# A change to a kernel

A Trainium2 kernel in raw Bass. Each change is traced through the code before it is run; then its result is given, and at the end why.

## The inputs

From the reference program:

~~~python
kernel_name = 'mk_adaln_d1_jaxref_r8_9a4510'
~~~

The reference program's inputs, by name, type and shape:

~~~text
L0_attn_x: float32 [8, 512, 128]
L0_attn_norm_w: float32 [128]
L0_attn_Wq: float32 [64, 128]
L0_attn_Wk: float32 [64, 128]
L0_attn_Wv: float32 [64, 128]
L0_attn_wi_w: float32 [1, 128]
L0_attn_wi_b: float32 [1]
L0_attn_wf_w: float32 [1, 128]
L0_attn_wf_b: float32 [1]
L0_attn_Wo: float32 [64, 128]
L0_attn_bo: float32 [64]
L0_attn_Wout: float32 [128, 64]
L0_ffn_Wr: float32 [128, 8]
L0_ffn_br: float32 [8]
L0_ffn_W1: float32 [8, 128, 256]
L0_ffn_b1: float32 [8, 256]
L0_ffn_W2: float32 [8, 256, 128]
L0_ffn_b2: float32 [8, 128]
L0_c: float32 [8, 128]
L0_wmod: float32 [128, 768]
~~~

## The kernel

This version passes the check below. Parts that the changes do not touch are left out, as marked.

~~~python
import concourse.bass as bass
from concourse import mybir
from contextlib import ExitStack
def adaln_mlstm_moe_kernel(
    nc: bass.Bass,
    x_in: bass.AP,
    norm_w: bass.AP,
    Wq: bass.AP,
    Wk: bass.AP,
    Wv: bass.AP,
    wi_w: bass.AP,
    wi_b: bass.AP,
    wf_w: bass.AP,
    wf_b: bass.AP,
    Wo: bass.AP,
    bo: bass.AP,
    Wout: bass.AP,
    Wr: bass.AP,
    br: bass.AP,
    W1: bass.AP,
    b1: bass.AP,
    W2: bass.AP,
# ... lines 23 to 26 left out
):
# ... lines 28 to 30 left out
    ALU = mybir.AluOpType
    ACT = mybir.ActivationFunctionType
    P = 128
    B, T, D = x_in.shape
    DH = Wq.shape[0]
    E = Wr.shape[1]
    FF = W1.shape[2]
    NT = T // P
    NU = FF // P
    N = E * NU
    LAG = 3
    NMOD = wmod.shape[1] // D
    LN_EPS, RMS_EPS = 1e-5, 1e-6
    SCALE = float(DH) ** -0.5
    FAR = 1e30
    NZ = DH + 2
    NVO = NZ + DH
    NS = DH + 1
    LO, LO2 = 32, 64
    GK = P
    R_C, R_B1, R_WI, R_WF, R_NORM, R_END = 0, B, B + E * NU, B + E * NU + 1, B + E * NU + 2, B + E * NU + 3
    WIDTH = [T - P * j for j in range(NT)]
    START = [sum(WIDTH[:j]) for j in range(NT)]
    NW = sum(WIDTH)
    CONSTS = 8 + E
    POOL_STEPS = (1, 8, 9, 10, 11, 12, 13, 14, 15)
    BEFORE_LAST_STEPS = (1, 8, 12, 13, 15)
    LAST_STEPS = (1, 4, 6, 8, 10, 12)
    WIDE_FILL = {8: 1, 9: 1, 10: 1, 11: 1, 12: 1, 13: 2}
    CHUNKS = ((0, 1), (1, 2), (2, 4), (4, E))
    ctx = ExitStack()
    with ctx:
        def sb(name, shape, dt=fp32):
            return ctx.enter_context(nc.sbuf_tensor(name, shape, dt))
        def sem(name):
            return ctx.enter_context(nc.semaphore(name))
        ident = sb("ident", [P, P])
        ones = sb("ones", [P, P])
        warm = sb("warm", [P, P])
        tri = sb("tri", [P, P])
        far = sb("far", [P, P])
        mean_col = sb("mean_col", [P, 1])
        neg_row = sb("neg_row", [1, T])
        iota_e = sb("iota_e", [P, E])
        minus_half = sb("minus_half", [P, NT])
        mask_e = sb("mask_e", [P, N, E])
        small_rows = sb("small_rows", [R_END, D])
        qk_raw = sb("qk_raw", [2 * DH, D])
        vo_raw = sb("vo_raw", [2 * DH, D])
        wout_raw = sb("wout_raw", [D, DH])
        wmod_sb = sb("wmod_sb", [D, NMOD * D])
        w1_raw = sb("w1_raw", [D, E, FF])
        w2_raw = sb("w2_raw", [P, E, NU, D])
        b2_raw = sb("b2_raw", [GK, D])
        wr_sb = sb("wr_sb", [D, E])
        zb_bc = sb("zb_bc", [P, 2])
        bo_bc = sb("bo_bc", [P, DH])
        br_bc = sb("br_bc", [P, E])
        cols = sb("cols", [P, R_END])
        silu_c = sb("silu_c", [P, B])
        tanh_c = sb("tanh_c", [P, B])
        mods = sb("mods", [P, NMOD, B])
        sign_g = sb("sign_g", [P, 2, B])
        mag_g = sb("mag_g", [P, 2, B])
        wqk = sb("wqk", [D, 2 * DH])
        wvzo = sb("wvzo", [D, NVO])
        woutT = sb("woutT", [DH, D])
        diag_ga = sb("diag_ga", [P, B, D])
        wout_ga = sb("wout_ga", [DH, B, D])
        w1_hi = sb("w1_hi", [D, E, FF], fp32r)
        w1_lo = sb("w1_lo", [D, E, FF], fp32r)
        w2_hi = sb("w2_hi", [P, E, NU, D], fp32r)
        w2_lo = sb("w2_lo", [P, E, NU, D], fp32r)
        neg_b1 = sb("neg_b1", [P, N])
        b1_sel = sb("b1_sel", [P, N, LO2 + E])
        b2_parts3 = sb("b2_parts3", [GK, D], fp32r)
        x_all = sb("x_all", [P, B * T])
        h2_hi = sb("h2_hi", [D, 2 * T], fp32r)
        h2_lo = sb("h2_lo", [D, 2 * T], fp32r)
        gate_rows = sb("gate_rows", [LO2 + E, T])
        gateT = sb("gateT", [GK, 2 * T], fp32r)
        gate_bc = [sb(f"gate_bc{k}", [P, E, T]) for k in range(2)]
        gates_d = nc.dram_tensor("gates_d", [B, E * T], fp32).ap()
        stats = [sb(f"stats{k}", [P, NT, 6]) for k in range(2)]
        mv = [sb(f"mv{k}", [P, NT, 2]) for k in range(2)]
        var_eps = [sb(f"var_eps{k}", [P, NT]) for k in range(2)]
        rstd = [sb(f"rstd{k}", [P, NT]) for k in range(2)]
        xn = [sb(f"xn{k}", [P, NT, D]) for k in range(2)]
        hT = sb("hT", [D, T])
        h_ga = sb("h_ga", [D, T])
        sq = sb("sq", [D, T])
        ms_eps = sb("ms_eps", [P, NT])
        rms = sb("rms", [P, NT])
        rms2 = sb("rms2", [P, NT])
        rms_inv = sb("rms_inv", [P, NT])
        kk = sb("kk", [2 * DH, T], fp32r)
        qq = sb("qq", [2 * DH, T], fp32r)
        qz = sb("qz", [2 * DH, T], fp32r)
        zg = sb("zg", [P, NT, 2])
        zp = sb("zp", [P, NT - 1])
        vs = sb("vs", [P, NT, NS])
        zo = sb("zo", [P, NT, DH])
        th = sb("th", [P, NT, DH])
        a_col = sb("a_col", [P, NT])
        m_row = sb("m_row", [1, T])
        mb = sb("mb", [P, NT, P])
        ew = sb("ew", [P, NW])
        den = sb("den", [P, NT])
        rden = sb("rden", [P, NT])
        uh = sb("uh", [P, NT, DH])
        hh = sb("hh", [P, NT, DH])
        hhT = sb("hhT", [DH, T])
        h2T = sb("h2T", [D, T])
        lg = sb("lg", [P, NT, E])
        mx = sb("mx", [P, NT, 8])
        ix = sb("ix", [P, NT, 8], u32)
        top_d = sb("top_d", [P, NT])
        top_e2 = sb("top_e2", [P, NT])
        top_s = sb("top_s", [P, NT])
        top_g = sb("top_g", [P, 2, NT])
        gate_a = sb("gate_a", [P, NT, E])
        gate_b = sb("gate_b", [P, NT, E])
        gates = sb("gates", [P, NT, LO2 + LO])
        hg = [sb(f"hg{k}", [P, T]) for k in range(4)]
        hg_hi = [sb(f"hg_hi{k}", [P, T], fp32r) for k in range(4)]
        hg_lo = [sb(f"hg_lo{k}", [P, T], fp32r) for k in range(4)]
        y_sb = sb("y_sb", [D, T])
        bank = [ctx.enter_context(nc.psum_tensor(f"bank{k}", [P, 512], fp32)) for k in range(8)]
        up_bank, b2_bank = bank[0:4], bank[4]
        bA, bB, bC = bank[5], bank[6], bank[7]
        s_small = sem("s_small")
# ... lines 162 to 209 left out
        s_kqlo = sem("s_kqlo")
        s_qz = sem("s_qz")
        s_ms = sem("s_ms")
        s_mse = sem("s_mse")
        s_rms = sem("s_rms")
        s_rms2 = sem("s_rms2")
        s_vz = sem("s_vz")
        s_z = sem("s_z")
        s_zp = sem("s_zp")
        s_v = sem("s_v")
        s_zo = sem("s_zo")
        s_th = sem("s_th")
        s_F = sem("s_F")
        s_a = sem("s_a")
        s_aT = sem("s_aT")
        s_M = sem("s_M")
        s_Mb = sem("s_Mb")
        s_mask = sem("s_mask")
        s_E = sem("s_E")
        s_S = sem("s_S")
        s_P = sem("s_P")
        s_pv = sem("s_pv")
        s_den = sem("s_den")
        s_rd = sem("s_rd")
        s_hh = sem("s_hh")
        s_hhT = sem("s_hhT")
        s_hhc = sem("s_hhc")
        s_x1p = sem("s_x1p")
        s_x1 = sem("s_x1")
        s_x2T = sem("s_x2T")
        s_h2 = sem("s_h2")
        s_h2hi = sem("s_h2hi")
        s_h2lo = sem("s_h2lo")
        s_lgp = sem("s_lgp")
        s_lg = sem("s_lg")
        s_mx = sem("s_mx")
        s_ix = sem("s_ix")
        s_td = sem("s_td")
        s_te = sem("s_te")
        s_ts = sem("s_ts")
        s_g1 = sem("s_g1")
        s_g2 = sem("s_g2")
        s_gab2 = sem("s_gab2")
        s_gates = sem("s_gates")
        s_gT = sem("s_gT")
        s_grow = sem("s_grow")
        s_gfirstT = sem("s_gfirstT")
        s_gfirst = sem("s_gfirst")
        s_gst = sem("s_gst")
        s_gbc = [sem(f"s_gbc{k}") for k in range(len(CHUNKS))]
        s_ghi = sem("s_ghi")
        s_glo = sem("s_glo")
        s_up = sem("s_up")
        s_hg = sem("s_hg")
        s_hghi = sem("s_hghi")
        s_lo_dve = sem("s_lo_dve")
        s_lo_pool = sem("s_lo_pool")
        s_dn = sem("s_dn")
        s_ysb = sem("s_ysb")
        s_yT = sem("s_yT")
        s_o = sem("s_o")
        s_out = sem("s_out")
        def vzo(j, start, stop):
            o = j % 2 * NVO
            return (bA, bB)[j // 2][:, o + start:o + stop]
        def gate_bank(start):
            return bank[3] if start else bB
        def y_banks(b):
            return ((bB, 0, T // 2), (bA, T // 2, T)) if b == B - 1 else ((bank[4], 0, T),)
        FIRST_GATE_BANK = {0: bank[4], B - 1: bA}
        block = ctx.enter_context(nc.Block())
        x_v = x_in.rearrange("b (j p) d -> b p j d", p=P)
        out_v = out.rearrange("b (j p) d -> b p j d", p=P)
        def row(ap, b):
            return ap[:, bass.ds(b * T, T)]
        def row2(ap, b):
            return ap[:, b % 2 * T:(b % 2 + 1) * T]
        def bcast(ap, n):
            return ap.unsqueeze(2).to_broadcast([ap.shape[0], ap.shape[1], n])
        def wait_apart(eng, of, value):
            eng.wait_ge(of, value)
        def pool_steps(b):
            return LAST_STEPS if b == B - 1 else BEFORE_LAST_STEPS if b == B - 2 else POOL_STEPS
        def los(b, n, by_pool):
            whole = sum(1 for r in range(b) for m in range(N) if (m in pool_steps(r)) == by_pool)
            return whole + sum(1 for m in range(n + 1) if (m in pool_steps(b)) == by_pool)
        def last_turns(body):
            body(B - 3, True, True, False, lambda n: True)
            body(B - 2, True, False, False, lambda n: True)
            body(B - 1, False, False, False, lambda n: n < N)
        @block.sync
        def _(sp):
            def load_x(b, n, of):
                sp.dma_start(x_all[:, b * T:(b + n) * T].rearrange("p (j d) -> p j d", j=n * NT),
                             x_v[b:b + n].rearrange("b p j d -> p b j d").rearrange("p b j d -> p (b j) d")).then_inc(of, 16)
            sp.dma_start(small_rows[R_C:R_C + B, :], c_in).then_inc(s_small, 16)
            sp.dma_start(small_rows[R_B1:R_WI, :], b1.rearrange("e (u f) -> (e u) f", f=P)).then_inc(s_small, 16)
            sp.dma_start(small_rows[R_WI:R_WF, :], wi_w).then_inc(s_small, 16)
            load_x(0, 1, s_x0)
            sp.dma_start(wout_raw[:, :], Wout).then_inc(s_wqko, 16)
            sp.dma_start(wmod_sb[:, :], wmod).then_inc(s_wmod, 16)
            load_x(1, 1, s_x_row1)
            sp.dma_start(wr_sb[:, :], Wr).then_inc(s_bc, 16)
            sp.dma_start(zb_bc[:, 0:1], wi_b.partition_broadcast(P)).then_inc(s_bc, 16)
            sp.dma_start(zb_bc[:, 1:2], wf_b.partition_broadcast(P)).then_inc(s_bc, 16)
            sp.dma_start(bo_bc[:, :], bo.partition_broadcast(P)).then_inc(s_bc, 16)
            sp.dma_start(br_bc[:, :], br.partition_broadcast(P)).then_inc(s_bc, 16)
            sp.dma_start(w1_raw[:, :, :], W1.rearrange("e h f -> h e f")).then_inc(s_w1, 16)
            sp.dma_start(w2_raw[:, :, :, :].rearrange("f e u h -> f (e u) h"),
                         W2.rearrange("e (u f) h -> f (e u) h", f=P)).then_inc(s_w2, 16)
            sp.dma_start(b2_raw[0:E, :], b2).then_inc(s_b2, 16)
            sp.dma_start(b2_raw[LO:LO + E, :], b2).then_inc(s_b2, 16)
            sp.dma_start(b2_raw[LO2:LO2 + E, :], b2).then_inc(s_b2, 16)
            load_x(2, B - 2, s_x_rest)
            def gates_out(b):
                sp.wait_ge(s_grow, b + 1)
                sp.dma_start(gates_d[b].rearrange("(e t) -> e t", e=E), gate_rows[0:E, :]).then_inc(s_gst, 16)
                if b >= 2:
                    sp.wait_ge(s_hg, (b - 1) * N)
                sp.wait_ge(s_gst, 16 * (b + 1))
                for k, (lo, hi) in enumerate(CHUNKS):
                    if k == 0 and b in FIRST_GATE_BANK:
                        continue
                    sp.dma_start(gate_bc[b % 2][:, lo:hi, :].rearrange("p e t -> p (e t)"),
                                 gates_d[b, lo * T:hi * T].partition_broadcast(P)).then_inc(s_gbc[k], 16)
            gates_out(0)
            for b in range(B):
                if b + 1 < B:
                    gates_out(b + 1)
                halves = y_banks(b)
                for k, (bank_, c0, c1) in enumerate(halves):
                    sp.wait_ge(s_o, b + 1 + k)
                    sp.dma_start(out_v[b, :, c0 // P:c1 // P, :],
                                 row(x_all, b)[:, c0:c1].rearrange("p (j d) -> p j d", d=D)).then_inc(s_out, 16)
            sp.wait_ge(s_out, 16 * (B + 1))
        @block.gpsimd
        def _(pool):
            g = nc.gpsimd
            pool.dma_start(vo_raw[0:DH, :], Wv).then_inc(s_wvo, 16)
            pool.dma_start(vo_raw[DH:2 * DH, :], Wo).then_inc(s_wvo, 16)
            g.memset(ident[:, :], 0.0).then_inc(s_pool, 1)
            g.memset(tri[:, :], 1.0).then_inc(s_pool, 1)
            g.memset(far[:, :], 0.0).then_inc(s_pool, 1)
            g.memset(minus_half[:, :], -0.5).then_inc(s_const, 1)
            g.memset(qz[0:DH, :].bitcast(fp32), 0.0).then_inc(s_const, 1)
            pool.wait_ge(s_pool, 3)
            g.affine_select(out=ident[:, :], in_=ident[:, :], compare_op=ALU.not_equal, fill=1.0, base=0,
                            pattern=[[-1, P]], channel_multiplier=1).then_inc(s_const, 1)
            g.memset(ones[:, :], 1.0).then_inc(s_const, 1)
            g.memset(mean_col[:, :], 1.0 / D).then_inc(s_const, 1)
            g.memset(neg_row[:, :], -3e38).then_inc(s_const, 1)
            for e in range(E):
                g.memset(iota_e[:, e:e + 1], float(e)).then_inc(s_const, 1)
            g.affine_select(out=tri[:, :], in_=tri[:, :], compare_op=ALU.is_ge, fill=0.0, base=0,
                            pattern=[[1, P]], channel_multiplier=-1).then_inc(s_const, 1)
            g.affine_select(out=far[:, :], in_=far[:, :], compare_op=ALU.is_ge, fill=FAR, base=0,
                            pattern=[[1, P]], channel_multiplier=-1).then_inc(s_const, 1)
            pool.wait_ge(s_const, CONSTS)
            def norm(k, b, first=False):
                wait_apart(pool, s_mv[k], b + 1)
                g.tensor_scalar(var_eps[k][:, :], mv[k][:, :, 1], LN_EPS, None, ALU.add).then_inc(s_ve[k], 1)
                if k == 0 and not first:
                    wait_apart(pool, s_xT, b)
                g.tensor_tensor(xn[k][:, :, :], row(x_all, b).rearrange("p (j d) -> p j d", j=NT),
                                bcast(mv[k][:, :, 0], D), ALU.subtract).then_inc(s_xc[k], 1)
                pool.wait_ge(s_ve[k], b + 1)
                g.tensor_tensor(rstd[k][:, :], var_eps[k][:, :], minus_half[:, :], ALU.pow).then_inc(s_rs[k], 1)
                pool.wait_ge(s_xc[k], b + 1)
                wait_apart(pool, s_rs[k], b + 1)
                g.tensor_tensor(xn[k][:, :, :], xn[k][:, :, :], bcast(rstd[k][:, :], D), ALU.mult).then_inc(s_xn[k], 1)
            def body(b, end, start, ahead, live, opening=False):
                m1, m2 = b + 1, b + 2
                for t in range(LAG, N + LAG):
                    if t == 7 and end:
                        norm(1, m1)
                    if t == 8 and start:
                        pool.wait_ge(s_mse, m2 + 1)
                        g.tensor_tensor(rms[:, :], ms_eps[:, :], minus_half[:, :], ALU.pow).then_inc(s_rms, 1)
                    if t == (11 if opening else 9 if b == -2 else 5) and ahead:
                        norm(0, b + 3)
                    if t == 10 and end:
# ... lines 391 to 401 left out
            g.affine_select(out=mask_e[:, :, :], in_=mask_e[:, :, :], compare_op=ALU.not_equal, fill=1.0, base=0,
                            pattern=[[1, E], [0, NU], [-1, E]], channel_multiplier=0).then_inc(s_mask0, 1)
            body(-2, False, True, True, lambda n: False)
            body(-1, True, True, True, lambda n: n >= N, opening=True)
# ... lines 406 to 409 left out
        def _(act):
            a = nc.scalar
            act.dma_start(small_rows[R_WF:R_NORM, :], wf_w).then_inc(s_small, 16)
            act.dma_start(small_rows[R_NORM:R_END, :], norm_w.rearrange("(a n) -> a n", a=1)).then_inc(s_small, 16)
            act.dma_start(qk_raw[0:DH, :], Wq).then_inc(s_wqko, 16)
            act.dma_start(qk_raw[DH:2 * DH, :], Wk).then_inc(s_wqko, 16)
            act.wait_ge(s_cols, 1)
            a.activation(tanh_c[:, :], cols[:, R_C:R_C + B], ACT.Tanh, scale=0.5).then_inc(s_tanhc, 1)
            act.wait_ge(s_mods, 1)
            def weights(p, j):
                last = a.activation(ew[:, START[j]:START[j] + P], mb[:, j, :], ACT.Exp, bias=a_col[:, j:j + 1], scale=-1.0)
                if j < NT - 1:
                    last = a.activation(ew[:, START[j] + P:START[j] + WIDTH[j]], bB[:, P * (j + 1):T],
                                        ACT.Exp, bias=a_col[:, j:j + 1], scale=-1.0)
                last.then_inc(s_E, 1)
            def body(b, end, start, ahead, live, weights_hi=False, opening=False):
                m1, m2 = b + 1, b + 2
                for t in range(LAG, N + LAG):
                    if t == 10 and end:
                        a.activation(row2(h2_hi, m1), bC[:, :], ACT.Identity, bias=mods[:, 3, bass.ds(m1, 1)],
                                     scale=mods[:, 4, bass.ds(m1, 1)]).then_inc(s_h2hi, 1)
                    if t == 7 and start:
                        act.wait_ge(s_qk, m2 + 1)
                        a.activation(kk[DH:2 * DH, :], bB[DH:2 * DH, :], ACT.Copy)
                        a.activation(qq[0:DH, :], bB[0:DH, :], ACT.Copy).then_inc(s_qkT, 1)
                        act.wait_ge(s_qkT, m2 + 1)
                        a.activation(qz[DH:2 * DH, :], qq[0:DH, :], ACT.Copy).then_inc(s_qz, 1)
                    if live(t - 1):
                        k = (t - 1) % 4
                        act.wait_ge(s_hg, b * N + t)
                        a.activation(hg_hi[k][:, :], hg[k][:, :], ACT.Copy).then_inc(s_hghi, 1)
                    if t == N and (opening or b == B - 2):
                        act.wait_ge(s_gfirstT, sorted(FIRST_GATE_BANK).index(m1) + 1)
                        a.activation(gate_bc[m1 % 2][:, 0, :], FIRST_GATE_BANK[m1][:, :], ACT.Copy).then_inc(s_gfirst, 1)
                    if weights_hi and t == 7:
                        act.wait_ge(s_w1, 16)
                        a.activation(w1_hi[:, :, :], w1_raw[:, :, :], ACT.Copy).then_inc(s_whi, 1)
                        act.wait_ge(s_w2, 16)
                        a.activation(w2_hi[:, :, :, :], w2_raw[:, :, :, :], ACT.Copy).then_inc(s_whi, 1)
                    if t == 4 and end:
                        act.wait_ge(s_hhT, m1 + 1)
                        a.activation(hhT[:, :], bB[0:DH, :], ACT.Copy).then_inc(s_hhc, 1)
                    if t == 5 and start:
                        act.wait_ge(s_xT, m2 + 1)
                        a.activation(hT[:, :], bA[:, :], ACT.Identity, bias=mods[:, 0, bass.ds(m2, 1)],
                                     scale=mods[:, 1, bass.ds(m2, 1)]).then_inc(s_hT, 1)
                    if t == 6 and start:
                        a.activation(sq[:, :], bA[:, :], ACT.Square, bias=mods[:, 0, bass.ds(m2, 1)],
                                     scale=mods[:, 1, bass.ds(m2, 1)]).then_inc(s_sq, 1)
                    if t == 8 and start:
                        if m2 == 0:
                            act.wait_ge(s_dve0, 3)
                        a.activation(h_ga[:, :], hT[:, :], ACT.Copy, scale=mods[:, 2, bass.ds(m2, 1)]).then_inc(s_hga, 1)
                    if t == 9 and end:
                        act.wait_ge(s_x2T, m1 + 1)
                        a.activation(h2T[:, :], bC[:, :], ACT.Identity, bias=mods[:, 3, bass.ds(m1, 1)],
                                     scale=mods[:, 4, bass.ds(m1, 1)]).then_inc(s_h2, 1)
                    if t == 10 and start:
                        act.wait_ge(s_zo, m2 + 1)
                        a.activation(th[:, :, :], zo[:, :, :], ACT.Tanh, scale=0.5).then_inc(s_th, 1)
                    if t == 12 and end:
                        act.wait_ge(s_td, m1 + 1)
                        a.activation(top_e2[:, :], top_d[:, :], ACT.Exp).then_inc(s_te, 1)
                    if t == (N - 2 if start else N - 3) and end:
                        act.wait_ge(s_gT, m1 + 1)
                        if m1 >= 1:
                            act.wait_ge(s_gst, 16 * m1)
                            act.wait_ge(s_glo, m1)
                        a.activation(gate_rows[:, :], gate_bank(start)[0:LO2 + E, :], ACT.Copy).then_inc(s_grow, 1)
                    if start and t in (14, 15, 16):
                        if t == 14:
                            act.wait_ge(s_mask, m2 + 1)
                        if t == 16:
                            weights(m2, 3)
                        weights(m2, t - 14)
                    if t == (N if opening else N - 1) and end:
                        act.wait_ge(s_grow, m1 + 1)
                        a.activation(row2(gateT, m1)[0:LO2 + E, :], gate_rows[:, :], ACT.Copy).then_inc(s_ghi, 1)
                if live(N - 1):
                    for k, (y, c0, c1) in enumerate(y_banks(b)):
                        act.wait_ge(s_dn, b * N + N + k)
                        a.activation(y_sb[:, c0:c1], y[:, c0:c1], ACT.Copy, scale=mods[:, 5, bass.ds(b, 1)]).then_inc(s_ysb, 1)
            body(-2, False, True, True, lambda n: False, weights_hi=True)
            body(-1, True, True, True, lambda n: n >= N, opening=True)
            for b in range(B - 3):
                body(b, True, True, True, lambda n: True)
            last_turns(body)
        @block.vector
        def _(dve):
            v = nc.vector
            def norm_stats(k, b):
                for j in range(NT):
                    last = v.bn_stats(stats[k][:, j, :], x_all[:, bass.ds(b * T + j * P, P)])
                last.then_inc(s_st[k], 1)
            def norm_aggr(k, b):
                wait_apart(dve, s_st[k], b + 1)
                for j in range(NT):
                    last = v.bn_aggr(mv[k][:, j, :], stats[k][:, j, :])
                last.then_inc(s_mv[k], 1)
            v.memset(warm[:, :], 0.0).then_inc(s_warm, 1)
            v.memset(gates[:, :, :], 0.0).then_inc(s_gz, 1)
            v.memset(gateT[:, :].bitcast(fp32), 0.0).then_inc(s_zero, 1)
            dve.wait_ge(s_colsT, 1)
            v.tensor_copy(cols[:, :], bank[0][:, 0:R_END]).then_inc(s_cols, 1)
            dve.wait_ge(s_tanhc, 1)
            v.scalar_tensor_tensor(silu_c[:, :], tanh_c[:, :], 1.0, cols[:, R_C:R_C + B], ALU.add, ALU.mult).then_inc(s_silu, 1)
            dve.wait_ge(s_x0, 16)
            norm_stats(0, 0)
            norm_aggr(0, 0)
            dve.wait_ge(s_wT, 1)
            nw = cols[:, R_NORM:R_NORM + 1]
            v.tensor_scalar(wqk[:, :], bank[1][:, 0:2 * DH], nw, SCALE, ALU.mult, ALU.mult)
            v.tensor_scalar(wvzo[:, 0:DH], bank[2][:, 0:DH], nw, None, ALU.mult)
            v.tensor_scalar(wvzo[:, DH:NZ], cols[:, R_WI:R_WF + 1], nw, None, ALU.mult)
            v.tensor_scalar(wvzo[:, NZ:NVO], bank[2][:, DH:2 * DH], nw, None, ALU.mult)
# ... lines 525 to 530 left out
            last.then_inc(s_mods, 1)
            for n, m in enumerate((2, 5)):
                v.tensor_scalar(sign_g[:, n, :], md[:, m, :], 0.0, 1.0, ALU.is_ge, ALU.mult)
                v.tensor_scalar(mods[:, m, :], md[:, m, :], 0.5, 0.25, ALU.mult, ALU.max)
# ... lines 535 to 544 left out
            def row_diag():
                dve.wait_ge(s_dve0, 3)
                v.tensor_tensor(diag_ga[:, :, :], ident[:, :].unsqueeze(1).to_broadcast([P, B, D]),
                                bcast(mods[:, 2, :], D), ALU.mult).then_inc(s_diag, 1)
            def row_weights():
                dve.wait_ge(s_gab, 2)
                for n in range(2):
                    v.scalar_tensor_tensor(wout_ga[:, 4 * n:4 * n + 4, :],
                                           bank[n][0:DH, :].rearrange("p (b d) -> p b d", b=4), 0.5,
                                           woutT[:, :].unsqueeze(1).to_broadcast([DH, 4, D]),
                                           ALU.mult, ALU.mult).then_inc(s_wga, 1)
            def b1_parts():
                dve.wait_ge(s_mask0, 3)
                v.tensor_scalar(neg_b1[:, :], cols[:, R_B1:R_WI], -1.0, None, ALU.mult)
                for o in (0, LO, LO2):
                    last = v.tensor_tensor(b1_sel[:, :, o:o + E], mask_e[:, :, :], bcast(cols[:, R_B1:R_WI], E), ALU.mult)
                last.then_inc(s_b1, 1)
            def b2_sums():
                dve.wait_ge(s_b2w, 1)
                dve.wait_ge(s_b2, 48)
                for o in (0, LO, LO2):
                    last = v.tensor_tensor(b2_raw[o:o + E, :], b2_raw[o:o + E, :], b2_bank[o:o + E, 0:D], ALU.add)
                last.then_inc(s_b2s, 1)
            def b2_split():
                v.memset(b2_parts3[:, :].bitcast(fp32), 0.0).then_inc(s_b2z, 1)
                dve.wait_ge(s_b2z, 1)
                dve.wait_ge(s_b2s, 1)
                for o in (0, LO, LO2):
                    last = v.tensor_copy(b2_parts3[o:o + E, :], b2_raw[o:o + E, :])
                last.then_inc(s_b2h, 1)
                dve.wait_ge(s_b2h, 1)
                v.tensor_tensor(b2_parts3[LO2:LO2 + E, :], b2_raw[LO2:LO2 + E, :], b2_parts3[LO2:LO2 + E, :].bitcast(fp32),
                                ALU.subtract).then_inc(s_b2l, 1)
            def weights_lo(n, q):
                raw, hi, lo = ((w1_raw, w1_hi, w1_lo), (w2_raw, w2_hi, w2_lo))[n]
                dve.wait_ge(s_whi, n + 1)
                v.tensor_tensor(lo[:, 2 * q:2 * q + 2], raw[:, 2 * q:2 * q + 2], hi[:, 2 * q:2 * q + 2].bitcast(fp32),
                                ALU.subtract).then_inc(s_wlo, 1)
            def scores_times_weights(m, j):
                src = (bC[:, 0:T], bA[:, 0:WIDTH[1]], bC[:, 0:WIDTH[2]], bA[:, WIDTH[1]:T])[j]
                dve.wait_ge(s_E, m * NT + (1, 2, 4, 3)[j])
                dve.wait_ge(s_S, m * NT + (1, 3, 4, 3)[j])
                w = ew[:, START[j]:START[j] + WIDTH[j]]
                v.tensor_tensor(w, w, src, ALU.mult).then_inc(s_P, 1)
            def out_rows(b):
                for k, (y, c0, c1) in enumerate(y_banks(b)):
                    dve.wait_ge(s_yT, b + 1 + k)
                    x_row = row(x_all, b)[:, c0:c1]
                    src = bank[4] if k else bC
                    v.tensor_tensor(x_row, x_row, src[:, 0:c1 - c0], ALU.add).then_inc(s_o, 1)
            def body(b, end, start, ahead, live, first=False, opening=False):
                m1, m2 = b + 1, b + 2
                def middle(t):
                    if end:
# ... lines 599 to 604 left out
                        if t == 11:
                            dve.wait_ge(s_lgp, m1 + 1)
                            v.tensor_tensor(lg[:, :, :], bC[:, 0:NT * E].rearrange("p (j e) -> p j e", j=NT),
                                            br_bc[:, :].unsqueeze(1).to_broadcast([P, NT, E]), ALU.add).then_inc(s_lg, 1)
                        if t == 12:
                            dve.wait_ge(s_mx, m1 + 1)
# ... lines 611 to 614 left out
                        if t == 13:
                            dve.wait_ge(s_te, m1 + 1)
                            v.tensor_scalar(top_s[:, :], top_e2[:, :], 1.0, None, ALU.add).then_inc(s_ts, 1)
                            dve.wait_ge(s_ix, m1 + 1)
                            v.tensor_tensor(gate_a[:, :, :], iota_b, ix[:, :, 0:1].to_broadcast([P, NT, E]), ALU.is_equal)
                            v.tensor_tensor(gate_b[:, :, :], iota_b, ix[:, :, 1:2].to_broadcast([P, NT, E]), ALU.is_equal)
                    if start:
                        if t == 7:
# ... lines 623 to 632 left out
                def after(t):
                    if end:
# ... lines 635 to 637 left out
                        if t == 5:
                            dve.wait_ge(s_x1p, m1 + 1)
                            v.tensor_tensor(row(x_all, m1), row(x_all, m1), bC[:, :], ALU.add).then_inc(s_x1, 1)
                        if t == (6 if start else 5):
                            if not start:
                                wait_apart(dve, s_x1, m1 + 1)
# ... lines 644 to 653 left out
                    if end and t == 13:
# ... lines 655 to 659 left out
                        dve.wait_ge(s_gab2, m1 + 1)
                        v.tensor_tensor(gates3, gate_a[:, :, :].unsqueeze(2).to_broadcast([P, NT, 3, E]),
                                        gate_b[:, :, :].unsqueeze(2).to_broadcast([P, NT, 3, E]), ALU.add).then_inc(s_gates, 1)
                    if start:
                        if t == 7:
# ... lines 665 to 668 left out
                            for j in range(NT):
                                last = v.scalar_tensor_tensor(zo[:, j, :], vzo(j, NZ, NVO), rms[:, j:j + 1],
                                                              bo_bc[:, :], ALU.mult, ALU.add)
                            last.then_inc(s_zo, 1)
                            dve.wait_ge(s_vz, m2 + 1)
                            for j in range(NT):
                                last = v.scalar_tensor_tensor(zg[:, j, :], vzo(j, DH, NZ), rms[:, j:j + 1],
                                                              zb_bc[:, :], ALU.mult, ALU.add)
                            last.then_inc(s_z, 1)
                            wait_apart(dve, s_z, m2 + 1)
                            v.tensor_tensor_scan(zp[:, :], ones[:, 0:NT - 1], zg[:, 0:NT - 1, 1], 0.0, ALU.mult, ALU.add).then_inc(s_zp, 1)
                            dve.wait_ge(s_rms2, m2 + 1)
                            for h in range(2):
                                last = v.tensor_tensor(vs[:, 2 * h:2 * h + 2, 0:DH], vz[h][:, :, 0:DH],
                                                       bcast(rms2[:, 2 * h:2 * h + 2], DH), ALU.mult)
                            last.then_inc(s_v, 1)
                        if t == 11:
                            dve.wait_ge(s_F, m2 + 1)
                            v.tensor_tensor(a_col[:, :], zg[:, :, 0], bA[:, F0:F0 + NT], ALU.subtract).then_inc(s_a, 1)
                        if t == (13 if opening else 12):
                            dve.wait_ge(s_aT, m2 + 1)
                            v.tensor_tensor_scan(m_row[0:1, :], bA[0:1, :], neg_row[0:1, :], -3e38, ALU.max, ALU.max).then_inc(s_M, 1)
                        if t == 13:
                            dve.wait_ge(s_Mb, m2 + 1)
                            v.tensor_tensor(mb[:, :, :], bB[:, :].rearrange("p (j t) -> p j t", j=NT),
                                            far[:, :].unsqueeze(1).to_broadcast([P, NT, P]), ALU.add).then_inc(s_mask, 1)
                        if t in (14, 15):
                            scores_times_weights(m2, t - 14)
                        if t == 16 and not opening:
                            scores_times_weights(m2, 3)
                            scores_times_weights(m2, 2)
                    if ahead and t == 4:
                        dve.wait_ge(s_xn[0], b + 3)
                        norm_aggr(0, b + 3)
                for t in range(LAG, N + LAG):
                    if b == B - 1 and t == LAG + 1:
                        out_rows(b - 1)
                    if opening and t == N:
                        scores_times_weights(m2, 3)
                        scores_times_weights(m2, 2)
                    if live(t):
                        n, k = t % N, t % 4
                        own = b if t < N else b + 1
                        if n < NU and own in FIRST_GATE_BANK:
                            dve.wait_ge(s_gfirst, sorted(FIRST_GATE_BANK).index(own) + 1)
                        elif n == 0:
                            dve.wait_ge(s_gbc[0], 16 * own)
                        elif n in [NU * lo for lo, hi in CHUNKS]:
                            dve.wait_ge(s_gbc[[NU * lo for lo, hi in CHUNKS].index(n)], 16 * (own + 1))
                        dve.wait_ge(s_up, b * N + (t + 1))
                        v.scalar_tensor_tensor(hg[k][:, :], up_bank[n % 4][:, :], neg_b1[:, n:n + 1],
                                               gate_bc[own % 2][:, n // NU, :], ALU.max, ALU.mult).then_inc(s_hg, 1)
                    if t == N + 1 and end:
                        dve.wait_ge(s_ghi, m1 + 1)
                        v.tensor_tensor(row2(gateT, m1)[LO:LO + E, :], gate_rows[LO:LO + E, :],
                                        row2(gateT, m1)[LO:LO + E, :].bitcast(fp32), ALU.subtract).then_inc(s_glo, 1)
                    if start or t not in (12, 13):
                        middle(t)
                    if live(t - 1) and (t - 1) % N not in pool_steps(b):
                        k = (t - 1) % 4
                        dve.wait_ge(s_hghi, b * N + t)
                        v.tensor_tensor(hg_lo[k][:, :], hg[k][:, :], hg_hi[k][:, :].bitcast(fp32), ALU.subtract).then_inc(s_lo_dve, 1)
                    if start or t not in (12, 13):
                        after(t)
                    if end and not start and t == 11:
                        for later in (12, 13):
                            middle(later)
                            after(later)
                    if first and t == 6:
                        row_diag()
                    if first and t == 12:
                        row_weights()
                    if first and t == 8:
                        b1_parts()
                    if first and t in (10, 11, 13, 17):
                        weights_lo(0, (10, 11, 13, 17).index(t))
                    if opening and t in (4, 6):
                        weights_lo(1, t - 4)
                        weights_lo(1, t - 3)
                    if opening and t == 6:
                        b2_sums()
                    if opening and t == 10:
                        b2_split()
                if start:
                    dve.wait_ge(s_pv, m2 + 1)
                    v.tensor_tensor(den[:, :], pv[:, :, DH], rms_inv[:, :], ALU.max).then_inc(s_den, 1)
                    dve.wait_ge(s_th, m2 + 1)
                    v.scalar_tensor_tensor(uh[:, :, :], th[:, :, :], 1.0, pv[:, :, 0:DH], ALU.add, ALU.mult)
                    dve.wait_ge(s_den, m2 * 2 + 1)
                    v.scalar_tensor_tensor(den[:, :], pv[:, :, DH], -1.0, den[:, :], ALU.mult, ALU.max).then_inc(s_den, 1)
                if live(N - 1) and b != B - 2:
                    out_rows(b)
            F0 = 8
            gates3 = gates[:, :, :].rearrange("p j (c w) -> p j c w", c=3)[:, :, :, 0:E]
            pv = bA[:, 0:NT * NS].rearrange("p (j n) -> p j n", j=NT)
            vz = [k[:, 0:2 * NVO].rearrange("p (j n) -> p j n", j=2) for k in (bA, bB)]
            iota_b = iota_e[:, :].unsqueeze(1).to_broadcast([P, NT, E])
            dve.wait_ge(s_bc, 80)
            dve.wait_ge(s_x_row1, 16)
# ... lines 768 to 774 left out
        def _(pe):
            t_ = nc.tensor
            def warm_up(n):
                for _ in range(n):
                    t_.matmul(bank[6][:, 0:P], warm[:, :], warm[:, :], start=True, stop=True)
# ... lines 780 to 798 left out
            def row_weights(n):
                pe.wait_ge(s_diag, 1)
                t_.matmul(bank[n][:, :], ones[:, :], diag_ga[:, 4 * n:4 * n + 4, :].rearrange("p b d -> p (b d)"),
                          start=True, stop=True).then_inc(s_gab, 1)
            def scores(j, dst):
                t_.matmul(dst, kk[:, j * P:(j + 1) * P], qq[:, j * P:T], start=True, stop=False)
                t_.matmul(dst, kk[:, j * P:(j + 1) * P], qz[:, j * P:T], start=False, stop=True).then_inc(s_S, 1)
            def chain(b, end, start, t):
# ... lines 807 to 847 left out
                if start:
                    if t == 11:
# ... lines 850 to 852 left out
                        F = bA[:, F0:F0 + NT]
# ... lines 854 to 882 left out
            def keep_busy(n):
                for _ in range(n):
                    t_.matmul(bank[3][:, 0:P], ident[:, :], ones[:, :], start=True, stop=True)
            def keep_busy_wide(n):
                for _ in range(n):
                    t_.matmul(bank[3][:, :], ident[:, :], w1_raw[:, 0:2, :].rearrange("p e f -> p (e f)"), start=True, stop=True)
            def b2_products(n0, n1):
                pe.wait_ge(s_b1, 1)
                pe.wait_ge(s_w2, 16)
                for n in range(n0, n1):
                    last = t_.matmul(b2_bank[0:LO2 + E, 0:D], b1_sel[:, n, :], w2_raw[:, n // NU, n % NU, :],
                                     start=n == 0, stop=n == N - 1)
                if n1 == N:
                    last.then_inc(s_b2w, 1)
            def first_gates(b):
                pe.wait_ge(s_grow, b + 1)
                t_.matmul(FIRST_GATE_BANK[b][:, :], ones[0:1, :], gate_rows[0:1, :], start=True, stop=True).then_inc(s_gfirstT, 1)
            def y_transposes(b):
                for k, (y, c0, c1) in enumerate(y_banks(b)):
                    pe.wait_ge(s_ysb, b + 1 + k)
                    dst = bank[4] if k else bC
                    for c in range(c0, c1, P):
                        last = t_.transpose(dst[:, c - c0:c - c0 + P], y_sb[:, c:c + P], ident[:, :])
                    last.then_inc(s_yT, 1)
            def body(b, end, start, ahead, live, first=False, opening=False):
                for t in range(LAG, N + LAG):
                    if b == B - 2 and t == N - 1:
                        first_gates(B - 1)
                    if first and t > LAG or opening and LAG < t < 8:
                        keep_busy(2)
                    if opening and t == 8:
# ... lines 914 to 920 left out
                    if live(t):
                        n = t % N
                        e, u = divmod(n, NU)
                        own = b if t < N else b + 1
                        if opening and t == N:
                            pe.wait_ge(s_wlo, 4)
                            pe.wait_ge(s_h2lo, 1)
                        if t == N and not opening:
                            pe.wait_ge(s_h2lo, own + 1)
                        if b * N + t >= 4:
                            pe.wait_ge(s_hg, b * N + (t - 3))
                        if t == N - 1 and end and start:
                            pe.wait_ge(s_grow, b + 2)
                        w_hi, w_lo = (w[:, e, u * P:(u + 1) * P] for w in (w1_hi, w1_lo))
                        hx, hl, dst = row2(h2_hi, own), row2(h2_lo, own), up_bank[n % 4][:, :]
                        t_.matmul(dst, w_hi, hx, start=True, stop=False)
                        t_.matmul(dst, w_lo, hx, start=False, stop=False)
                        t_.matmul(dst, w_hi, hl, start=False, stop=True).then_inc(s_up, 1)
                    if live(t - LAG):
                        n, k = (t - LAG) % N, (t - LAG) % 4
                        e, u = divmod(n, NU)
                        w_hi, w_lo = w2_hi[:, e, u, :], w2_lo[:, e, u, :]
                        if b == 0 and n == 0:
# ... lines 944 to 946 left out
                        if n == 0 and b in FIRST_GATE_BANK:
                            pe.wait_ge(s_gfirst, sorted(FIRST_GATE_BANK).index(b) + 1)
                        for part, (y, c0, c1) in enumerate(y_banks(b)):
                            t_.matmul(y[:, c0:c1], w_hi, hg_hi[k][:, c0:c1], start=n == 0, stop=False)
                            t_.matmul(y[:, c0:c1], w_lo, hg_hi[k][:, c0:c1], start=False, stop=False)
# ... lines 952 to 954 left out
                            if n in pool_steps(b):
                                pe.wait_ge(s_lo_pool, los(b, n, True))
                            else:
                                pe.wait_ge(s_lo_dve, los(b, n, False))
                            last = t_.matmul(y[:, c0:c1], w_hi, hg_lo[k][:, c0:c1], start=False, stop=n == N - 1)
                            if part == 0 or n == N - 1:
                                last.then_inc(s_dn, 1)
                    if t == (N - 3 if opening or not start else N - 2) and end:
                        if opening:
                            keep_busy_wide(WIDE_FILL[t])
# ... lines 965 to 1003 left out
_INS = ["L0_attn_x", "L0_attn_norm_w", "L0_attn_Wq", "L0_attn_Wk", "L0_attn_Wv", "L0_attn_wi_w", "L0_attn_wi_b",
        "L0_attn_wf_w", "L0_attn_wf_b", "L0_attn_Wo", "L0_attn_bo", "L0_attn_Wout", "L0_ffn_Wr", "L0_ffn_br",
        "L0_ffn_W1", "L0_ffn_b1", "L0_ffn_W2", "L0_ffn_b2", "L0_c", "L0_wmod"]
def kernel(**inputs):
# ... lines 1008 to 1013 left out
    for name in _INS:
        a = _np.ascontiguousarray(inputs[name])
        arrays[f"in_{name}_dram"] = a
        args.append(nc.dram_tensor(f"in_{name}_dram", a.shape, _mybir.dt.from_np(a.dtype), kind="ExternalInput").ap())
    shape = inputs["L0_attn_x"].shape
    args.append(nc.dram_tensor("out_0_dram", shape, _mybir.dt.float32, kind="ExternalOutput").ap())
# ... lines 1020 to 1023 left out
~~~

## The check

Each version is built for the chip and then run in the instruction-level simulator with its race detector on. The run must end, and the outputs must be finite and agree with the reference within bounds. A version can fail by a data race, a semaphore race, a deadlock, NaN or inf, wrong values, a read of memory that it has not written, or a refusal by the build. The simulator fills memory that was never written with NaN and refuses most reads of bytes that still belong to an earlier tile. The race detector takes semaphore waits and drains, with what follows from them, as order. Queue order serves between TensorE's matmuls and transposes, except in the row-tile case below; on another engine it does not order a compute instruction's write after an earlier compute instruction's read, whatever the distance. It also counts as data races, when nothing orders them, two engines on one PSUM bank and 32-partition quadrant, reads included; two matmuls from different row tiles of one tiling mode into one bank and quadrant; and two Pool instructions in which different Q7 cores both read or both write the same 16 partitions, the cores being counted from each operand's start partition. A wait on an engine's compute instruction covers its earlier compute instructions. Most reads of SBUF or PSUM bytes last written under another tensor's name are refused, padding included.

## Change 1, to the kernel above

~~~diff
--- before.py
+++ after.py
@@ -110,7 +110,6 @@
         gate_rows = sb("gate_rows", [LO2 + E, T])
         gateT = sb("gateT", [GK, 2 * T], fp32r)
         gate_bc = [sb(f"gate_bc{k}", [P, E, T]) for k in range(2)]
-        gates_d = nc.dram_tensor("gates_d", [B, E * T], fp32).ap()
         stats = [sb(f"stats{k}", [P, NT, 6]) for k in range(2)]
         mv = [sb(f"mv{k}", [P, NT, 2]) for k in range(2)]
         var_eps = [sb(f"var_eps{k}", [P, NT]) for k in range(2)]
@@ -255,7 +254,6 @@
         s_grow = sem("s_grow")
         s_gfirstT = sem("s_gfirstT")
         s_gfirst = sem("s_gfirst")
-        s_gst = sem("s_gst")
         s_gbc = [sem(f"s_gbc{k}") for k in range(len(CHUNKS))]
         s_ghi = sem("s_ghi")
         s_glo = sem("s_glo")
@@ -322,16 +320,14 @@
             sp.dma_start(b2_raw[LO2:LO2 + E, :], b2).then_inc(s_b2, 16)
             load_x(2, B - 2, s_x_rest)
             def gates_out(b):
-                sp.wait_ge(s_grow, b + 1)
-                sp.dma_start(gates_d[b].rearrange("(e t) -> e t", e=E), gate_rows[0:E, :]).then_inc(s_gst, 16)
                 if b >= 2:
                     sp.wait_ge(s_hg, (b - 1) * N)
-                sp.wait_ge(s_gst, 16 * (b + 1))
+                sp.wait_ge(s_grow, b + 1)
                 for k, (lo, hi) in enumerate(CHUNKS):
                     if k == 0 and b in FIRST_GATE_BANK:
                         continue
-                    sp.dma_start(gate_bc[b % 2][:, lo:hi, :].rearrange("p e t -> p (e t)"),
-                                 gates_d[b, lo * T:hi * T].partition_broadcast(P)).then_inc(s_gbc[k], 16)
+                    for e in range(lo, hi):
+                        sp.dma_start(gate_bc[b % 2][:, e, :], gate_rows[e:e + 1, :].unsqueeze(1).to_broadcast([1, P, T])).then_inc(s_gbc[k], 16)
             gates_out(0)
             for b in range(B):
                 if b + 1 < B:
@@ -473,7 +469,9 @@
                     if t == (N - 2 if start else N - 3) and end:
                         act.wait_ge(s_gT, m1 + 1)
                         if m1 >= 1:
-                            act.wait_ge(s_gst, 16 * m1)
+                            for c, (lo, hi) in enumerate(CHUNKS):
+                                if c or m1 > 1:
+                                    act.wait_ge(s_gbc[c], 16 * (hi - lo) * (m1 if c else m1 - 1))
                             act.wait_ge(s_glo, m1)
                         a.activation(gate_rows[:, :], gate_bank(start)[0:LO2 + E, :], ACT.Copy).then_inc(s_grow, 1)
                     if start and t in (14, 15, 16):
@@ -714,7 +712,8 @@
                         elif n == 0:
                             dve.wait_ge(s_gbc[0], 16 * own)
                         elif n in [NU * lo for lo, hi in CHUNKS]:
-                            dve.wait_ge(s_gbc[[NU * lo for lo, hi in CHUNKS].index(n)], 16 * (own + 1))
+                            c = [NU * lo for lo, hi in CHUNKS].index(n)
+                            dve.wait_ge(s_gbc[c], 16 * (CHUNKS[c][1] - CHUNKS[c][0]) * (own + 1))
                         dve.wait_ge(s_up, b * N + (t + 1))
                         v.scalar_tensor_tensor(hg[k][:, :], up_bank[n % 4][:, :], neg_b1[:, n:n + 1],
                                                gate_bc[own % 2][:, n // NU, :], ALU.max, ALU.mult).then_inc(s_hg, 1)
~~~

### Trace

1. The diff, in order.
   - Hunk 1 drops the DRAM tensor `gates_d`.
   - Hunk 2 drops `s_gst`.
   - Hunk 3, SP `gates_out`: the store and its wait go. `s_hg` is now waited before `s_grow`. Each chunk becomes one DMA per expert, from `gate_rows[e:e+1, :]` broadcast to `gate_bc[b % 2][:, e, :]`, each adding 16 to `s_gbc[k]`.
   - Hunk 4, ACT: the `s_gst` wait before the `gate_rows` overwrite becomes waits on `s_gbc[c]`.
   - Hunk 5, DVE: chunk waits are scaled by chunk size.

2. Sizes. `wout_ga[:, 4 * n:4 * n + 4, :]` for n in 0, 1 gives B = 8. `WIDE_FILL` and `POOL_STEPS` up to 15 fit N = 16. `w1_raw[:, 0:2, :]` filling a 512-column bank gives FF = 256, so NU = 2 and E = 8. T = 512. Chunk sizes are 1, 1, 2, 4; `FIRST_GATE_BANK` has keys 0 and 7.

3. Removed names. Printed uses of `gates_d` and `s_gst` were the store, its SP wait, the broadcast source and the ACT wait; all four are changed. Left-out parts of body, middle, after, chain and kernel cannot be searched. No printed line keeps a stale name.

4. Is the new source operand legal? `gate_rows[e:e+1, :]` is one partition by 512. `unsqueeze(1)` then `to_broadcast([1, P, T])` gives dims [row,1], [0,128], [1,512]. The zero step stays inside partition e, so no later dim walks partitions; the Trainium skill's DMA page warns only against later dims that step whole partitions or run past the row, and says a source may repeat. The destination is 128 partitions of 512 contiguous fp32 at e*512, each element named once. Both sides hold 65,536 elements of fp32, with no cast, so SP may issue it. The slowest non-unit dim is 128 on both sides, giving 16 engines and about 8 runs each, far below the descriptor limit.

5. Does [1,128,512] against [128,512] offend the builder? Element order agrees: destination partition p receives copy p of the row. The shapes differ by a leading unit dim. No printed DMA plainly shows such a pair, and the Trainium skill does not say whether the builder wants equal shapes. This stays a residual risk, not a found fault.

6. Is `gate_rows` written before the DMA reads it? ACT writes `gate_rows[:, :]` whole and increments `s_grow`; SP runs `sp.wait_ge(s_grow, b + 1)` just before the loop. Rows 0 to 7 are within `LO2 + E` = 72. The data goes directly, so the old DRAM read-after-write concern leaves with its wait.

7. Is the overwrite of `gate_rows` safe from the DMA reads? For m1 = 1, row 0's DMAs are chunks 1, 2, 3, since chunk 0 is skipped for key 0. ACT waits `s_gbc[1]` >= 16, `s_gbc[2]` >= 32, `s_gbc[3]` >= 64: the exact totals of 1, 2 and 4 DMAs. The guard `if c or m1 > 1` skips chunk 0. For m1 = 4, rows 0 to 3 give 64, 128, 256 and chunk 0 covers rows 1 to 3, 48; the code asks 16*1*3 = 48. For m1 = 7, 112, 224, 448 and 96, the last being rows 1 to 6. Every DMA reading the old row has landed before the copy.

8. Other readers of `gate_rows`. DVE's subtraction into `gateT` is covered by `act.wait_ge(s_glo, m1)`. ACT's own copy into `gateT` raises `s_ghi`, which DVE awaits before `s_glo`, so that read too is ordered. PE's `first_gates(0)` raises `s_gfirstT`, on which ACT waits at t == N of the opening body, before m1 = 1. `first_gates(7)` has no later overwrite.

9. Can several DMAs on one semaphore satisfy a wait with a mixture? The Trainium skill's DMA page warns that increments of two DMAs in flight can fill each other's count. DVE asks, for chunk 2, 16*2*(own+1): at own = 0, 32, which needs both DMAs complete; at own = 7, 256. Chunk 3 asks 64 and 512. Could row b+1's DMAs increment before row b's finish? Row b+1's need `s_grow` >= b+2, which ACT raises only after step 7's waits on all of row b. So every wait is met by one set of increments. Chunk 0 keeps `16 * own`: row 1 needs 16, row 6 needs 96; rows 0 and 7 take the `s_gfirst` branch for n < 2.

10. Is `gate_bc` overwritten too soon? For row b, `sp.wait_ge(s_hg, (b - 1) * N)` means rows 0 to b-2 have all been consumed; row b-2 is the last user of slot b % 2. At b = 2, 16; at b = 7, 96. The wait only moved earlier on the same queue and still precedes the DMAs. Chunk 0 of rows 0 and 7 is written by ACT. For row 7 in body 6, ACT has already waited `s_hg` >= 6*16 + 15 or so, well past row 5's reads. Those ACT bytes and SP's e >= 1 slices do not overlap.

11. Could the new ACT wait deadlock? In body(b) at t = 14 (13 in the no-start bodies), ACT needs row b's broadcasts. SP issues them in iteration b-1, after `s_o` >= b-1 (output of row b-2, done at the end of body(b-2)), `s_hg` >= (b-1)*16 and `s_grow` >= b+1, raised in body(b-1). At b = 6: `s_o` >= 5 is row 4, stored at the end of body 4; the late `out_rows(6)` is not involved. At m1 = 1, `gates_out(0)` and chunks of row 0 need only `s_grow` >= 1, from body(-1). Row 7's DMAs need `s_o` >= 6, from body 5, and `s_grow` >= 8, from body 6. Nothing waits forward in a ring.

12. Queue effects. DVE's n = 2 of row b, at t = 18 of body b-1, needs `s_gbc[1]`; its DMA needs `s_grow` from t = 14 (13 in the no-start bodies) of that body on ACT, as before. ACT's later steps before that copy do not depend on DVE's t = 18. SBUF use does not grow.

13. Weighing. The riskiest new access is the direct DMA read of `gate_rows` against ACT's next overwrite; `act.wait_ge(s_gbc[c], 16 * (hi - lo) * (m1 if c else m1 - 1))` closes it, and the same wait keeps rows apart on each semaphore. What remains is the shape pair of step 5, which the builder might refuse. The forecast is a pass, with refusal by the build as the main alternative.

Verdict before the run: it passes the check (chance of passing: 77 in 100).

### Result

The version passed the check. It also gave the right result on a Trainium2 chip.

## Why change 1 passed

A near version failed with a semaphore race:

~~~text
SemaphoreRace: DVE (I-1318) waits for semaphore $206 s_gbc2 >= 16, which can be met by SP (I-72) (incremented it to 16) and also by SP (I-73) (incremented it to 32): on hardware the wait may pass after either.
~~~

From that version to this one:

~~~diff
--- before.py
+++ after.py
@@ -111,5 +111,4 @@
         gateT = sb("gateT", [GK, 2 * T], fp32r)
         gate_bc = [sb(f"gate_bc{k}", [P, E, T]) for k in range(2)]
-        gates_d = nc.dram_tensor("gates_d", [B, E * T], fp32).ap()
         stats = [sb(f"stats{k}", [P, NT, 6]) for k in range(2)]
         mv = [sb(f"mv{k}", [P, NT, 2]) for k in range(2)]
@@ -256,5 +255,4 @@
         s_gfirstT = sem("s_gfirstT")
         s_gfirst = sem("s_gfirst")
-        s_gst = sem("s_gst")
         s_gbc = [sem(f"s_gbc{k}") for k in range(len(CHUNKS))]
         s_ghi = sem("s_ghi")
@@ -472,5 +470,7 @@
                         act.wait_ge(s_gT, m1 + 1)
                         if m1 >= 1:
-                            act.wait_ge(s_gst, 16 * m1)
+                            for c, (lo, hi) in enumerate(CHUNKS):
+                                if c or m1 > 1:
+                                    act.wait_ge(s_gbc[c], 16 * (hi - lo) * (m1 if c else m1 - 1))
                             act.wait_ge(s_glo, m1)
                         a.activation(gate_rows[:, :], gate_bank(start)[0:LO2 + E, :], ACT.Copy).then_inc(s_grow, 1)
@@ -713,5 +713,6 @@
                             dve.wait_ge(s_gbc[0], 16 * own)
                         elif n in [NU * lo for lo, hi in CHUNKS]:
-                            dve.wait_ge(s_gbc[[NU * lo for lo, hi in CHUNKS].index(n)], 16 * (own + 1))
+                            c = [NU * lo for lo, hi in CHUNKS].index(n)
+                            dve.wait_ge(s_gbc[c], 16 * (CHUNKS[c][1] - CHUNKS[c][0]) * (own + 1))
                         dve.wait_ge(s_up, b * N + (t + 1))
                         v.scalar_tensor_tensor(hg[k][:, :], up_bank[n % 4][:, :], neg_b1[:, n:n + 1],
~~~

The easy place to break is the count on `s_gbc[k]`. `gates_out` now issues one DMA per expert, each adding 16, so chunk 2 gets two DMAs per row and chunk 3 gets four. The near version still waited `16 * (own + 1)`. Its message says so directly: DVE (I-1318) waits for `s_gbc2 >= 16`, which SP (I-72, to 16) and SP (I-73, to 32) can both meet. Passing at 16 would not show that both slices had landed. The Trainium skill's DMA page agrees: increments of DMAs in flight on one semaphore can fill each other's count.

The new line waits `16 * (CHUNKS[c][1] - CHUNKS[c][0]) * (own + 1)`, which is 32 for row 0 of chunk 2 and 64 for chunk 3: the full totals, met only when every DMA is done. Rows stay apart because ACT waits `s_gbc[c]` for all earlier DMAs before it overwrites `gate_rows` and raises `s_grow`, on which SP waits for the next row. The same wait orders SP's direct reads of `gate_rows` before the overwrite.

The near version's ACT wait `act.wait_ge(s_gst, 16 * m1)` had no printed increment left, so a hang there is likely, but the run reported the race. The deciding rule comes from the message and the DMA page.

The trace in hindsight. The forecast was right. Step 9 decided it: full totals of 32 and 64 at row 0, with the rows kept apart by the waits of step 7, whose counts 16, 32, 64, then 64, 128, 256, 48, then 112, 224, 448, 96 recount correctly. Step 5's open doubt, the [1, P, T] source against a [P, T] destination, is settled: the build took it and the chip gave the right result. Step 3 could not search the left-out lines for `s_gst` and `gates_d`, and step 8 relies on a call of `first_gates(0)` that is not printed.

To carry over. When one DMA is split into several on the same semaphore, rescale every wait on it to the full total, and check that the next batch cannot start before that total is reached; move any wait that guarded the source's reuse to the new readers' semaphores.
